# A change to a kernel

A Trainium2 kernel in raw Bass. Each change is traced through the code before it is run; then its result is given, and at the end why.

## The inputs

From the reference program:

~~~python
kernel_name = 'mk_seq_preln_d2_jaxref_r8_1499e8'
~~~

The reference program's inputs, by name, type and shape:

~~~text
L0_attn_hidden_states: float32 [4, 1024, 128]
L0_attn_wq: float32 [128, 128]
L0_attn_bq: float32 [128]
L0_attn_wk: float32 [128, 128]
L0_attn_bk: float32 [128]
L0_attn_wv: float32 [128, 128]
L0_attn_bv: float32 [128]
L0_attn_wo: float32 [128, 128]
L0_attn_bo: float32 [128]
L0_attn_wfq: float32 [128, 128]
L0_attn_bfq: float32 [128]
L0_attn_wfg: float32 [128, 128]
L0_attn_bfg: float32 [128]
L0_attn_up: float32 [16, 1, 8]
L0_attn_uz: float32 [16, 1, 8]
L0_ffn_gate_w: float32 [64, 128]
L0_ffn_gate_b: float32 [64]
L0_ffn_w1: float32 [64, 88, 128]
L0_ffn_w2: float32 [64, 128, 88]
L0_ffn_w3: float32 [64, 88, 128]
L0_ffn_ws1: float32 [176, 128]
L0_ffn_ws2: float32 [128, 176]
L0_ffn_ws3: float32 [176, 128]
L1_attn_ln1_g: float32 [128]
L1_attn_ln1_b: float32 [128]
L1_attn_wq: float32 [128, 128]
L1_attn_wk: float32 [128, 128]
L1_attn_wv: float32 [128, 128]
L1_attn_wo: float32 [128, 128]
L1_attn_bo: float32 [128]
L1_attn_ln2_g: float32 [128]
L1_attn_ln2_b: float32 [128]
L1_attn_w_ff1: float32 [128, 512]
L1_attn_b_ff1: float32 [512]
L1_attn_w_ff2: float32 [512, 128]
L1_attn_b_ff2: float32 [128]
L1_attn_w_d: float32 [128, 128]
L1_attn_b_d: float32 [128]
L1_ffn_router_w: float32 [8, 128]
L1_ffn_gate_w: float32 [8, 128, 256]
L1_ffn_gate_b: float32 [8, 256]
L1_ffn_up_w: float32 [8, 128, 256]
L1_ffn_up_b: float32 [8, 256]
L1_ffn_down_w: float32 [8, 256, 128]
L1_ffn_down_b: float32 [8, 128]
~~~

## The kernel

This version passes the check below. Parts that the changes do not touch are left out, as marked.

~~~python
from contextlib import ExitStack
import concourse.bass as bass
from concourse import mybir
F32 = mybir.dt.float32
F32R = mybir.dt.float32r
BF16 = mybir.dt.bfloat16
I32 = mybir.dt.int32
U32 = mybir.dt.uint32
ALU = mybir.AluOpType
ACT = mybir.ActivationFunctionType
X_AXIS = mybir.AxisListType.X
P = 128
D = 128
B, S = 4, 1024
NT = B * S // P
TB = S // P
H0, DH0 = 16, 8
GH = 4
NG = H0 // GH
R = 32
EPS = 1e-5
START = 1
def stand_alone(eng):
    eng.nop(nofuse=True)
class Steps:
    def __init__(self, eng, sem, base=0, alone=False):
        self.eng, self.sem, self.base, self.alone, self.n = eng, sem, base, alone, 0
    def done(self, ins):
        ins.then_inc(self.sem, 1)
        self.n += 1
    def settle(self):
        self.eng.wait_ge(self.sem, self.base + self.n)
        if self.alone:
            stand_alone(self.eng)
    def do(self, ins):
        self.done(ins)
        self.settle()
def project_batches(nc, t, sem, ps):
    ctx = ExitStack()
    with ctx:
        def sb(name, shape, dt=F32):
            return ctx.enter_context(nc.sbuf_tensor(name, shape, dt))
# ... lines 43 to 49 left out
        mv = sb("mv", [P, TB, 2])
# ... lines 51 to 53 left out
        xT = sb("xT", [P, S])
# ... lines 55 to 62 left out
        X, qkv, gco = t["X"], t["qkv"], t["gco"]
        loaded, own, rst, trd, act, pe = (sem(n) for n in (
# ... lines 65 to 85 left out
        DVE_STEPS = TB + 11
        ACT_STEPS = 2 + 1 + 2 + 1
        PE_STEPS = 5
# ... lines 89 to 136 left out
        def _(a):
            a.wait_ge(loaded, N_LOADED)
            with a.Fori(0, B) as b:
# ... lines 140 to 142 left out
                for c in range(2):
                    a.wait_ge(pe, b * PE_STEPS + 2)
                    s.done(a.activation(qT[:, c * 512:(c + 1) * 512], ps[2 + c][:], ACT.Identity,
                                        bias=cols[:, 0:1]))
                a.wait_ge(pe, b * PE_STEPS + 4)
                a.wait_ge(own, 3 + b * DVE_STEPS + TB + 5)
                for c in range(2):
                    s.done(a.activation(cT[:, c * 512:(c + 1) * 512], ps[2 + c][:], ACT.Tanh,
                                        bias=cbias[:, 1:2]))
# ... lines 152 to 186 left out
def attend(nc, t, sem, ps):
    ctx = ExitStack()
    with ctx:
        def sb(name, shape, dt=F32):
            return ctx.enter_context(nc.sbuf_tensor(name, shape, dt))
# ... lines 192 to 203 left out
        mx, rowmax = sb("mx", [P, TB, GH, 2]), sb("rowmax", [P, TB, GH])
# ... lines 205 to 225 left out
        FIRST = sorted(halves(0, "Q", 0) + halves(0, "K", 0) + maxima(0.1, 0) + halves(5.2, "Q", 1)
# ... lines 227 to 240 left out
        NF, NE = len(FIRST), len(batch_events(False))
        NFD, NED = by_dve(FIRST), by_dve(batch_events(False))
        assert NE % NB == 0
        class Events:
# ... lines 245 to 250 left out
            def bank(self, n):
# ... lines 252 to 255 left out
        def _(sp):
# ... lines 257 to 260 left out
            rows = t["ybuf"].rearrange("(p n) d -> p (n d)", p=P)
# ... lines 262 to 269 left out
        def _(pool):
# ... lines 271 to 286 left out
            def build(b, u):
# ... lines 288 to 291 left out
                part = lambda w: qkv[:, tiles, w * D + g * R:w * D + (g + 1) * R]\
# ... lines 293 to 329 left out
        def _(e):
            def turned(b, kind, u, c):
                return START + (b * NG + u) * 4 + (2 if kind == "K" else 0) + c + 1
            def event(b, ev, n):
                _, kind, u, at = ev.events[n]
                bank = ev.bank(n)
# ... lines 336 to 405 left out
            first = Events(FIRST)
# ... lines 407 to 412 left out
        def _(a):
            def operands(b, ev, n):
                _, kind, u, c = ev.events[n]
                bank, half = ev.bank(n), slice(c * 512, (c + 1) * 512)
# ... lines 417 to 442 left out
            first = Events(FIRST)
# ... lines 444 to 450 left out
        def _(dve):
# ... lines 452 to 454 left out
            def event(b, ev, n):
                _, kind, u, at = ev.events[n]
                bank = ev.bank(n)
# ... lines 458 to 489 left out
            first = Events(FIRST)
# ... lines 491 to 495 left out
CH = 4
NC = NT // CH
E0, K0, CAP, I0 = 64, 6, 64, 88
SI = 2 * I0
ROW = 2 * D
N_TOK = B * S
# ... lines 502 to 507 left out
    s.do(dve.scalar_tensor_tensor(out=tmp[:, 0, :], in0=tmp[:, 0, :], scalar=0.25, in1=tmp[:, 0, :],
                                  op0=ALU.mult, op1=ALU.mult))
    s.do(dve.tensor_tensor(mv[:, 1, :], tmp[:, 0, :], tmp[:, 1, :], ALU.add))
STATS_STEPS = 7
def output_projection(nc, t, sem, ps):
    ctx = ExitStack()
    with ctx:
        def sb(name, shape, dt=F32):
            return ctx.enter_context(nc.sbuf_tensor(name, shape, dt))
# ... lines 517 to 520 left out
        X, att, mv = t["X"], t["att"], t["mv"]
        loaded, biased, taken, turned, turned_sb, proj, added, own, varr = (sem("p3_" + n) for n in (
# ... lines 523 to 557 left out
                        last = e.transpose(ps[i][:, k * P:(k + 1) * P], ctile[:, i, k, :], t["ident"][:])
# ... lines 559 to 580 left out
def gate_and_shared(nc, t, sem, ps):
    ctx = ExitStack()
    with ctx:
        def sb(name, shape, dt=F32):
            return ctx.enter_context(nc.sbuf_tensor(name, shape, dt))
# ... lines 586 to 591 left out
        mx, den = sb("gmx", [P, 2, CH]), sb("gden", [P, 2, CH])
        sc = sb("gsc", [P, CH, E0])
        sel, rep, mask = sb("sel", [P, CH, E0]), sb("rep", [P, CH, E0]), sb("mask", [P, CH, E0])
# ... lines 595 to 598 left out
        hid = sb("hid", [I0, 2, 2 * CH * P])
        X, mv, keys = t["X"], t["mv"], t["keys"]
        (loaded, norm, turned, turned_sb, up, sil, hrd, down, gat, ex, own, kt, stored, ysum) = (
            sem("p4_" + n) for n in ("loaded", "x_normed", "turned", "turned_copied", "up_done", "silu_done",
                                     "hidden_ready", "down_done", "gate_done", "exp_done", "dve_steps",
                                     "keys_turned", "rows_stored", "z_added"))
        block = ctx.enter_context(nc.Block())
        rows = t["rows"].rearrange("(c k p) r -> c p k r", k=CH, p=P)
        DVE_STEPS = 9 + 3 * CH
        FIRST = 2
# ... lines 609 to 623 left out
        def _(a):
            with a.Fori(0, NC // 2) as c2:
                for i in range(2):
# ... lines 627 to 633 left out
                    a.activation(silu[:], t["bank23"][0:I0, :], ACT.Silu).then_inc(sil, 1)
        @block.tensor
        def _(e):
            e.wait_ge(loaded, 16 * 6)
            with e.Fori(0, NC // 2) as c2:
                for i in range(2):
# ... lines 640 to 643 left out
                    last.then_inc(turned, 1)
# ... lines 645 to 662 left out
                    last.then_inc(down, 1)
                    e.wait_ge(own, FIRST + (c + 1) * DVE_STEPS)
# ... lines 665 to 669 left out
        def _(dve):
            dve.wait_ge(loaded, 16 * 6)
# ... lines 672 to 680 left out
            with dve.Fori(0, NC // 2) as c2:
                for i in range(2):
                    c = 2 * c2 + i
                    s = Steps(dve, own, FIRST + c * DVE_STEPS, alone=True)
                    dve.wait_ge(stored, START + 16 * c)
# ... lines 686 to 688 left out
                    bc = lambda ap: ap.unsqueeze(2).broadcast_to([P, CH, E0])
# ... lines 690 to 692 left out
                    dve.wait_ge(sil, c + 1)
                    dve.tensor_tensor(hid[:, i, :], silu[:], t["bank45"][0:I0, :], ALU.mult).then_inc(hrd, 1)
                    dve.wait_ge(ex, c + 1)
# ... lines 696 to 714 left out
                    dve.wait_ge(down, c + 1)
                    xc = X[:, bass.ds(c * CH, CH), :]
                    dve.tensor_tensor(xc, xc, ps[6][:].rearrange("p (k d) -> p k d", k=CH),
                                      ALU.add).then_inc(ysum, 1)
                    dve.wait_ge(kt, START + c + 1)
                    dve.tensor_copy(keys[:, bass.ds(c * CH * P, CH * P)], ps[7][0:E0, :]).then_inc(t["keys_in"], 1)
            dve.wait_ge(t["keys_in"], NC)
def pick_slots(nc, t, sem, ps):
    ctx = ExitStack()
    with ctx:
        def sb(name, shape, dt=F32):
            return ctx.enter_context(nc.sbuf_tensor(name, shape, dt))
# ... lines 727 to 729 left out
        first = sb("firstk", [P, CAP])
# ... lines 731 to 734 left out
        own, turned = sem("p5_dve_steps"), sem("p5_turned")
        block = ctx.enter_context(nc.Block())
        @block.vector
        def _(dve):
# ... lines 739 to 750 left out
            dve.wait_ge(turned, 1)
# ... lines 752 to 759 left out
        def _(e):
            e.wait_ge(own, t["pick_steps"] - 5)
            e.transpose(ps[0][0:CAP, 0:E0], found[:], t["ident"][0:E0, 0:E0]).then_inc(turned, 1)
def routed_experts(nc, t, sem, ps):
    ctx = ExitStack()
    with ctx:
        def sb(name, shape, dt=F32):
            return ctx.enter_context(nc.sbuf_tensor(name, shape, dt))
        GT = 4
        NGR = E0 // 2 // GT
        EG = 2 * GT
# ... lines 771 to 777 left out
        xT = sb("xgT", [P, GT * P])
        silu = sb("silu5", [I0, GT * P])
        hid = sb("hid5", [I0, GT * P])
        sr = sb("scorerank", [P, GT, 2])
        dst = sb("dstf", [P, GT])
        wl, ixr, gth, turned, turned_sb, up, sil, hrd, down, own, sct, yrd = (sem("p6_" + n) for n in (
# ... lines 784 to 786 left out
        DVE_STEPS = EG + 4
        tok, full, gidx = t["tok"], t["full"], t["gidx"]
        @block.sync
        def _(sp):
            for counter in (down, yrd, hrd):
                sp.sem_inc(counter, START)
            with sp.Fori(0, NGR // 2) as g2:
                for i in range(2):
                    g = 2 * g2 + i
                    sp.wait_ge(down, START + g)
                    sp.dma_start(w1[:, i, :], t["w1T"][:, bass.ds(g * EG * I0, EG * I0)]).then_inc(wl, 16)
                    sp.dma_start(w3[:, i, :], t["w3T"][:, bass.ds(g * EG * I0, EG * I0)]).then_inc(wl, 16)
                    sp.dma_start(w2[:, i, :], t["w2T"][:, bass.ds(g * EG * D, EG * D)]).then_inc(wl, 16)
        @block.gpsimd
        def _(pool):
# ... lines 802 to 809 left out
            with pool.Fori(0, NGR // 2) as g2:
                for i in range(2):
# ... lines 812 to 814 left out
                    pool.tensor_copy(sidx[i][:], gidx[:, bass.ds(g * GT, GT)]).then_inc(ixr, 1)
# ... lines 816 to 827 left out
        def _(a):
            with a.Fori(0, NGR // 2) as g2:
                for i in range(2):
                    g = 2 * g2 + i
                    a.wait_ge(turned, g + 1)
                    a.activation(xT[:], ps[0][:], ACT.Copy).then_inc(turned_sb, 1)
                    a.wait_ge(up, g + 1)
                    a.activation(silu[:], ps[1][0:I0, :], ACT.Silu).then_inc(sil, 1)
        @block.tensor
        def _(e):
            with e.Fori(0, NGR // 2) as g2:
                for i in range(2):
# ... lines 840 to 843 left out
                    last.then_inc(turned, 1)
# ... lines 845 to 859 left out
                    last.then_inc(down, 1)
        @block.vector
        def _(dve):
            with dve.Fori(0, NGR // 2) as g2:
                for i in range(2):
# ... lines 865 to 883 left out
                    dve.wait_ge(sil, g + 1)
                    dve.tensor_tensor(hid[:], silu[:], ps[2][0:I0, :], ALU.mult).then_inc(hrd, 1)
                    dve.wait_ge(down, START + g + 1)
                    dve.tensor_tensor(yo[i][:], ps[3][:].rearrange("p (k d) -> p k d", k=GT),
                                      sr[:, :, 0].unsqueeze(2).broadcast_to([P, GT, D]),
                                      ALU.mult).then_inc(yrd, 1)
H1, DH1 = 4, 32
FF = 4 * D
E1, F1 = 8, 256
KSCALE = DH1 ** -0.25
def rstd_of(pool, t, own, steps, ready):
    pool.wait_ge(own, steps)
    pool.tensor_tensor(t["mv"][:, 1, :], t["mv"][:, 1, :], t["neg_half"][:, 0:NT], ALU.pow).then_inc(ready, 1)
def normalise_chunk(dve, out, src, mv, c):
    for k in range(CH):
        tile = c * CH + k
        last = dve.tensor_scalar(out[:, k, :], src[:, tile, :], mv[:, 0, bass.ds(tile, 1)],
                                 mv[:, 1, bass.ds(tile, 1)], ALU.subtract, ALU.mult)
    return last
def combine(nc, t, sem, ps):
    ctx = ExitStack()
    with ctx:
        def sb(name, shape, dt=F32):
            return ctx.enter_context(nc.sbuf_tensor(name, shape, dt))
# ... lines 908 to 910 left out
        X, XO, mv = t["X"], t["XO"], t["mv"]
        ld, summed, added, stat, own, var1, nrm = (sem("p7_" + n) for n in (
# ... lines 913 to 916 left out
        def _(sp):
            for counter in (summed,):
                sp.sem_inc(counter, START)
            with sp.Fori(0, NC // 2) as c2:
                for i in range(2):
                    c = 2 * c2 + i
                    sp.wait_ge(summed, START + c)
                    sp.dma_start(yk[:, i, :, :], y[c]).then_inc(ld, 16)
# ... lines 925 to 930 left out
        def _(dve):
            with dve.Fori(0, NC // 2) as c2:
                for i in range(2):
                    c = 2 * c2 + i
                    dve.wait_ge(ld, (c + 1) * 16)
# ... lines 936 to 941 left out
                    dve.tensor_tensor(xc, xc, ysum[:], ALU.add).then_inc(added, 1)
                    dve.wait_ge(added, c + 1)
                    for k in range(CH):
                        dve.bn_stats(stats[:, c * CH + k, :], X[:, c * CH + k, :]).then_inc(stat, 1)
# ... lines 946 to 948 left out
            with dve.Fori(0, NC) as c:
                normalise_chunk(dve, XO[:, bass.ds(c * CH, CH), :], X, mv, c).then_inc(nrm, 1)
                dve.wait_ge(nrm, c + 1)
# ... lines 952 to 955 left out
def linear_attention(nc, t, sem, ps):
    ctx = ExitStack()
    with ctx:
        def sb(name, shape, dt=F32):
            return ctx.enter_context(nc.sbuf_tensor(name, shape, dt))
        CB = TB // CH
# ... lines 962 to 975 left out
        XO, mv = t["XO"], t["mv"]
        ld, own, nrm, act, pe, biased, stat, rst, own2 = (sem("p8_" + n) for n in (
# ... lines 978 to 980 left out
        DVE_STEPS, ACT_STEPS, PE_STEPS = 6 * CB + 5 + 2, 4 * CB + 1 + 2, 4 * CB + 4
        @block.sync
        def _(sp):
            for dst, n in ((wk[:], "l1_wk"), (wqv[:, 0:D], "l1_wq"), (wqv[:, D:2 * D], "l1_wv"),
                           (wo[:], "l1_wo"), (block32[:], "block32")):
                sp.dma_start(dst, t[n]).then_inc(ld, 16)
            sp.dma_start(bo[:], t["l1_bo"].partition_broadcast(P)).then_inc(ld, 16)
            for i, n in enumerate(("ln1_g", "ln1_b")):
                sp.dma_start(lncol[:, i:i + 1], t[n].rearrange("(p a) -> p a", a=1)).then_inc(ld, 16)
        LOADED = 16 * 8
        @block.gpsimd
        def _(pool):
            pool.wait_ge(ld, LOADED)
            with pool.Fori(0, B) as b:
                pool.wait_ge(nrm, (b + 1) * CB)
# ... lines 996 to 1001 left out
        def _(e):
            e.wait_ge(ld, LOADED)
            with e.Fori(0, B) as b:
                a0, d0 = b * ACT_STEPS, b * DVE_STEPS
                for c in range(CB):
                    e.wait_ge(nrm, b * CB + c + 1)
# ... lines 1008 to 1041 left out
                e.wait_ge(own, d0 + DVE_STEPS)
        @block.scalar
        def _(a):
            a.wait_ge(ld, LOADED)
# ... lines 1046 to 1069 left out
        def _(dve):
            dve.wait_ge(ld, LOADED)
            with dve.Fori(0, B) as b:
                a0, p0 = b * ACT_STEPS, b * PE_STEPS
                s = Steps(dve, own, b * DVE_STEPS)
                for c in range(CB):
                    normalise_chunk(dve, h[:, c, :, :], XO, mv, b * CB + c).then_inc(nrm, 1)
                for c in range(CB):
# ... lines 1078 to 1083 left out
                    for j in range(2):
                        v = ps[2 + j][:].rearrange("p (k w h d) -> p k w h d", k=2, w=2, h=H1)
                        for k in range(2):
                            m = qm[:, (2 * j + k) * H1:(2 * j + k + 1) * H1]
                            last = dve.tensor_tensor(
                                qs[:, 2 * j + k, :].rearrange("p (h d) -> p h d", h=H1), v[:, k, 0, :, :],
                                m.unsqueeze(2).broadcast_to([P, H1, DH1]), ALU.subtract)
# ... lines 1091 to 1095 left out
                    s.done(dve.tensor_tensor(qs[:].rearrange("p k (h d) -> p (k h) d", h=H1), q4,
                                             qd[:].unsqueeze(2).broadcast_to([P, CH * H1, DH1]), ALU.mult))
# ... lines 1098 to 1101 left out
                s.do(dve.tensor_scalar(km[:, 1:2], km[:, 0:1], -KSCALE, None, ALU.mult))
# ... lines 1103 to 1106 left out
                s.do(dve.scalar_tensor_tensor(out=cmat[:], in0=ps[5][:, 0:D], scalar=krec[:],
                                              in1=block32[:], op0=ALU.mult, op1=ALU.mult))
                dve.wait_ge(pe, p0 + 4 * CB + 4)
                dve.wait_ge(biased, b + 1)
                for c in range(CB):
                    xc = XO[:, bass.ds(b * TB + c * CH, CH), :]
                    s.done(dve.tensor_tensor(xc, xc, ps[6 + c][:].rearrange("p (k d) -> p k d", k=CH),
                                             ALU.add))
# ... lines 1115 to 1117 left out
                assert s.n == DVE_STEPS, (s.n, DVE_STEPS)
            dve.wait_ge(stat, NT)
            finish_stats(dve, Steps(dve, own2), stats, mv, tmp, NT)
def feed_forward(nc, t, sem, ps):
    ctx = ExitStack()
    with ctx:
        def sb(name, shape, dt=F32):
            return ctx.enter_context(nc.sbuf_tensor(name, shape, dt))
        NF = FF // P
        wf1, wf2, wd = sb("wf1", [P, FF]), sb("wf2", [P, NF, D]), sb("wd", [P, D])
        lncol, bf1 = sb("ln2col", [P, 2]), sb("bf1", [P, NF])
        bf2, bd = sb("bf2", [P, D]), sb("bd", [P, D])
        h, hT = sb("h2", [P, 2, CH, D]), sb("h2T", [P, CH * P])
        f = sb("f2", [P, NF, CH * P])
        y, yT = sb("y2", [P, CH, D]), sb("y2T", [P, CH * P])
        yb = sb("yb2", [P, 2, CH, D])
        stats, tmp = sb("stats9", [P, NT, 6]), sb("tmp9", [P, 2, NT])
        X, XO, mv = t["X"], t["XO"], t["mv"]
        ld, nrm, turned, hts, f1, gl, f2, ysum, yturned, yts, d1, xs, stat, own, rst, yb_r, xb_r = (
            sem("p9_" + n) for n in (
                "loaded", "normed", "turned", "turned_copied", "ff1_done", "gelu_done", "ff2_done",
                "y_summed", "y_turned", "y_copied", "wd_done", "x_added", "stats", "dve_steps",
                "rstd_ready", "y_biased", "x_biased"))
        block = ctx.enter_context(nc.Block())
        @block.sync
        def _(sp):
            for counter in (ysum, yts, xs, gl, f2, turned, yturned):
                sp.sem_inc(counter, START)
            for dst, n in ((wf1[:], "w_ff1"), (wd[:], "w_d")):
                sp.dma_start(dst, t[n]).then_inc(ld, 16)
            sp.dma_start(wf2[:], t["w_ff2"].rearrange("(f p) d -> p f d", p=P)).then_inc(ld, 16)
            sp.dma_start(bf1[:], t["b_ff1"]).then_inc(ld, 16)
            sp.dma_start(bf2[:], t["b_ff2"].partition_broadcast(P)).then_inc(ld, 16)
# ... lines 1151 to 1156 stand in the diff
            pool.wait_ge(ld, LOADED)
            with pool.Fori(0, NC // 2) as c2:
                for i in range(2):
                    c = 2 * c2 + i
                    cs = bass.ds(c * CH, CH)
                    pool.wait_ge(ysum, START + c)
                    pool.tensor_tensor(yb[:, i, :, :], XO[:, cs, :],
# ... lines 1164 to 1169 stand in the diff
        def _(e):
            e.wait_ge(ld, LOADED)
            def back(c):
                e.wait_ge(gl, START + (c + 1) * NF)
                e.wait_ge(ysum, START + c)
                for k in range(CH):
                    for n in range(NF):
                        last = e.matmul(ps[5][:, k * D:(k + 1) * D], f[:, n, k * P:(k + 1) * P], wf2[:, n, :],
                                        start=(n == 0), stop=(n == NF - 1))
                last.then_inc(f2, 1)
                e.wait_ge(ysum, START + c + 1)
                e.wait_ge(yts, START + c)
                for k in range(CH):
                    last = e.transpose(ps[6][:, k * P:(k + 1) * P], y[:, k, :], t["ident"][:])
                last.then_inc(yturned, 1)
                e.wait_ge(yts, START + c + 1)
# ... lines 1186 to 1190 left out
            with e.Fori(0, NC // 2) as c2:
                for i in range(2):
                    c = 2 * c2 + i
                    e.wait_ge(nrm, c + 1)
                    for k in range(CH):
                        last = e.transpose(ps[0][:, k * P:(k + 1) * P], h[:, i, k, :], t["ident"][:])
                    last.then_inc(turned, 1)
                    e.wait_ge(hts, c + 1)
                    for n in range(NF):
                        e.wait_ge(gl, START + c * NF + n)
# ... lines 1201 to 1204 left out
        def _(a):
            a.wait_ge(ld, LOADED)
            with a.Fori(0, NC) as c:
                a.wait_ge(turned, START + c + 1)
                a.activation(hT[:], ps[0][:], ACT.Identity, bias=lncol[:, 1:2],
                             scale=lncol[:, 0:1]).then_inc(hts, 1)
                a.wait_ge(f2, START + c)
                for n in range(NF):
                    a.wait_ge(f1, c * NF + n + 1)
                    a.activation(f[:, n, :], ps[1 + n][:], ACT.Gelu_apprx_tanh,
                                 bias=bf1[:, n:n + 1]).then_inc(gl, 1)
                a.wait_ge(yturned, START + c + 1)
                a.activation(yT[:], ps[6][:], ACT.Copy).then_inc(yts, 1)
        @block.vector
        def _(dve):
            with dve.Fori(0, NC // 2) as c2:
                for i in range(2):
                    c = 2 * c2 + i
                    dve.wait_ge(turned, START + c)
                    normalise_chunk(dve, h[:, i, :, :], XO, mv, c).then_inc(nrm, 1)
                    dve.wait_ge(f2, START + c + 1)
                    dve.wait_ge(yb_r, c + 1)
                    dve.wait_ge(yturned, START + c)
                    dve.tensor_tensor(y[:], ps[5][:].rearrange("p (k d) -> p k d", k=CH), yb[:, i, :, :],
                                      ALU.add).then_inc(ysum, 1)
                    dve.wait_ge(d1, c + 1)
                    dve.wait_ge(xb_r, c + 1)
                    xc = X[:, bass.ds(c * CH, CH), :]
                    dve.tensor_tensor(xc, xc, ps[7][:].rearrange("p (k d) -> p k d", k=CH),
                                      ALU.add).then_inc(xs, 1)
                    dve.wait_ge(xs, START + c + 1)
                    for k in range(CH):
# ... lines 1237 to 1408 stand in the diff
            return c.enter_context(nc.sbuf_tensor(name, shape, dt))
        def sem(name):
            return ctx.enter_context(nc.semaphore(name))
        psum = ctx.enter_context(nc.psum_tensor("psum", [P, 4096], F32))
        ps = [psum[:, i * 512:(i + 1) * 512] for i in range(8)]
        t["tp"] = t["bank01"] = psum[:, 0:1024]
        t["bank23"], t["bank45"], t["tp2"] = psum[:, 1024:2048], psum[:, 2048:3072], psum[:, 3072:4096]
        t["scores"] = psum[:, 0:2048].rearrange("p (a b c) -> p a b c", a=2, b=2)
        ident = sb("ident", [P, P])
        t["X"] = sb("X", [P, NT, D])
        t["mv"] = sb("mv_all", [P, 2, NT])
        t["neg_half"] = sb("neg_half", [P, NT])
        t["stat_sem"], t["keys_in"] = sem("p3_stats"), sem("p4_keys_in")
        consts = sem("constants")
        with nc.Block() as block:
            @block.sync
            def _(sp):
                sp.dma_start(ident[:], t["ident"]).then_inc(consts, 16)
# ... lines 1427 to 1430 left out
        t["ident"] = ident
        with ExitStack() as c:
            t["qkv"] = sb("qkv", [P, NT, 3 * D], F32, c)
            t["att"] = t["qkv"][:, :, 0:D]
            with ExitStack() as c2:
                t["gco"] = sb("gco", [P, NT, 2, H0], F32, c2)
                project_batches(nc, t, sem, ps)
                attend(nc, t, sem, ps)
            output_projection(nc, t, sem, ps)
        with ExitStack() as c:
            for n, dt in (("slotv", F32), ("tok", F32), ("full", F32), ("gidx", I32)):
                t[n] = sb(n, [P, E0 // 2], dt, c)
            with ExitStack() as c2:
                t["keys"] = sb("keys", [E0, N_TOK], F32, c2)
                gate_and_shared(nc, t, sem, ps)
                pick_slots(nc, t, sem, ps)
            routed_experts(nc, t, sem, ps)
# ... lines 1448 to 1453 stand in the diff
    u = np.arange(S, dtype=np.float64) - S // 2
    u2_low = np.mod(u * u, 128)
    one = np.ones(S)
    krows = np.stack([u * u - u2_low, u2_low, u * u - u2_low, u2_low, u, u, -one, -one], -1)
    part = np.arange(P)
    return {
        "ident": np.eye(P, dtype=np.float32),
        "kconst": np.ascontiguousarray(krows.reshape(TB, P, 8).transpose(1, 0, 2).astype(np.float32)),
        "hmask": (part[:, None] // DH0 == np.arange(H0)[None]).astype(np.float32),
        "block32": (part[:, None] // DH1 == part[None] // DH1).astype(np.float32),
        "tokv": (N_TOK - P * np.arange(NT)[None] - part[:, None]).astype(np.float32),
    }
def kernel(**inputs):
    import numpy as np
    import concourse.bacc as bacc
    from concourse.bass_utils import run_bass_kernel_spmd
# ... lines 1470 to 1490 left out
    for n in ("gate_b", "up_b"):
        arrays[n + "1"] = f1[n].reshape(E1 * F1 // P, P).T
# ... lines 1493 to 1496 left out
    t["rows"] = nc.dram_tensor("token_rows", (N_TOK, ROW), F32, kind="Internal").ap()
    t["ybuf"] = nc.dram_tensor("pick_rows", (N_TOK * K0, D), F32, kind="Internal").ap()
# ... lines 1499 to 1501 left out
~~~

## The check

Each version is built for the chip and then run in the instruction-level simulator with its race detector on. The run must end, and the outputs must be finite and agree with the reference within bounds. A version can fail by a data race, a semaphore race, a deadlock, NaN or inf, wrong values, a read of memory that it has not written, or a refusal by the build. The simulator fills memory that was never written with NaN and refuses most reads of bytes that still belong to an earlier tile.

## Change 1, to the kernel above

~~~diff
--- before.py
+++ after.py
@@ -1151,6 +1151,7 @@
             sp.dma_start(bd[:], t["b_d"].partition_broadcast(P)).then_inc(ld, 16)
             for i, n in enumerate(("ln2_g", "ln2_b")):
                 sp.dma_start(lncol[:, i:i + 1], t[n].rearrange("(p a) -> p a", a=1)).then_inc(ld, 16)
+            t["w7"]["load"](sp)
         LOADED = 16 * 8
         @block.gpsimd
         def _(pool):
@@ -1164,6 +1165,7 @@
                                        bf2[:].unsqueeze(1).broadcast_to([P, CH, D]), ALU.add).then_inc(yb_r, 1)
                     pool.tensor_tensor(X[:, cs, :], X[:, cs, :],
                                        bd[:].unsqueeze(1).broadcast_to([P, CH, D]), ALU.add).then_inc(xb_r, 1)
+            t["w7"]["do_split"](pool)
             rstd_of(pool, t, own, STATS_STEPS, rst)
             pool.wait_ge(rst, 1)
         @block.tensor
@@ -1237,172 +1239,254 @@
                         dve.bn_stats(stats[:, c * CH + k, :], X[:, c * CH + k, :]).then_inc(stat, 1)
             dve.wait_ge(stat, NT)
             finish_stats(dve, Steps(dve, own), stats, mv, tmp, NT)
+def chunks(eng, body):
+    body(0, 0, True, False)
+    with eng.Fori(0, NC // 2 - 1) as c2:
+        for i in range(2):
+            body(2 * c2 + 1 + i, (1 + i) % 2, False, False)
+    body(NC - 1, 1, False, True)
+def expert_weights(nc, t, sb, sem):
+    NF = F1 // P
+    w = {n: sb(n, [P, E1, F1]) for n in ("gate7", "up7")}
+    for n in ("gate7", "up7"):
+        w[n + "_high"], w[n + "_low"] = sb(n + "h", [P, E1, F1], F32R), sb(n + "l", [P, E1, F1], F32R)
+    w["down7"] = sb("down7", [P, E1, NF, D])
+    w["loaded"], w["split_high"], w["split"] = (sem("w7_" + n) for n in ("loaded", "high_parts", "low_parts"))
+    def load(sp):
+        for dst, n in (("gate7", "gate_w1"), ("up7", "up_w1")):
+            sp.dma_start(w[dst][:], t[n].rearrange("e d f -> d e f")).then_inc(w["loaded"], 16)
+        sp.dma_start(w["down7"][:].rearrange("p e n d -> p (e n) d"),
+                     t["down_w1"].rearrange("e (n p) d -> p (e n) d", p=P)).then_inc(w["loaded"], 16)
+    def split(pool):
+        pool.wait_ge(w["loaded"], 48)
+        for n in ("gate7", "up7"):
+            pool.tensor_copy(w[n + "_high"][:], w[n][:]).then_inc(w["split_high"], 1)
+        pool.wait_ge(w["split_high"], 2)
+        for n in ("gate7", "up7"):
+            pool.tensor_tensor(w[n + "_low"][:], w[n][:], w[n + "_high"][:].bitcast(F32), ALU.subtract)\
+                .then_inc(w["split"], 1)
+        pool.wait_ge(w["split"], 2)
+    w["load"], w["do_split"] = load, split
+    return w
 def experts_of_two(nc, t, sem, ps):
     ctx = ExitStack()
     with ctx:
         def sb(name, shape, dt=F32):
             return ctx.enter_context(nc.sbuf_tensor(name, shape, dt))
         NF = F1 // P
+        w = t["w7"]
+        wdn = w["down7"]
+        gate, upw = ([w[n + "_high"], w[n + "_low"]] for n in ("gate7", "up7"))
         rw = sb("rw", [P, E1])
-        wg, wu = sb("wg7", [P, E1, F1]), sb("wu7", [P, E1, F1])
-        wdn = sb("wdn7", [P, E1, NF, D])
         bg, bu = sb("bg7", [P, E1, NF]), sb("bu7", [P, E1, NF])
         bdn = sb("bdn7", [E1, D])
-        xf, xT = sb("xf7", [P, 2, CH, D]), sb("xf7T", [P, 2, CH * P])
+        xf, xT = sb("xf7", [P, CH, D]), sb("xf7T", [P, CH * P])
+        xh, xl = sb("xf7h", [P, 2, CH * P], F32R), sb("xf7l", [P, 2, CH * P], F32R)
         sc, rep, top = sb("sc7", [P, CH, E1]), sb("rep7", [P, CH, E1]), sb("top7", [P, CH, 8])
-        prob, mx, pw = sb("prob7", [P, CH, E1]), sb("mx7", [P, CH]), sb("pw7", [P, CH, E1])
+        prob, mx, pw = sb("prob7", [P, CH, E1]), sb("mx7", [P, CH]), sb("pw7", [P, 2, CH, E1])
         pT = sb("pT7", [E1, CH * P])
         sil = sb("sil7", [P, 2, CH * P])
         hid = sb("hid7", [P, 2, NF, CH * P])
         acc = sb("acc7", [P, 2, CH, D])
         X, mv = t["X"], t["mv"]
-        ld, nrm, turned, xts, own, ex, rt, pt, ptr, db, gu, sl, hd, dn, ac, st = (sem("p10_" + n) for n in (
-            "loaded", "normed", "turned", "turned_copied", "dve_steps", "exp_done", "routed", "p_turned", "p_copied",
-            "bias_done", "gate_up_done", "silu_done", "hidden_ready", "down_done", "accumulated", "stored"))
+        ld, nrm, turned, xts, xls, own, ex, rt, pt, ptr, db, ini, gu, sl, hd, dn, ac, st = (
+            sem("p10_" + n) for n in (
+                "loaded", "normed", "turned", "turned_copied", "low_ready", "dve_steps", "exp_done", "routed",
+                "p_turned", "p_copied", "bias_done", "acc_begun", "gate_up_done", "silu_done",
+                "hidden_ready", "down_done", "accumulated", "stored"))
         block = ctx.enter_context(nc.Block())
         DVE_STEPS = 12 + 2 * CH
         UN = E1 * NF
+        ADDS = E1 * CH
         out = t["out"].rearrange("b (n k p) d -> (b n) p k d", k=CH, p=P)
         @block.sync
         def _(sp):
-            for counter in (hd, turned, st):
+            for counter in (hd, turned, st, ac, ini, rt):
                 sp.sem_inc(counter, START)
             sp.dma_start(rw[:], t["router_wT"]).then_inc(ld, 16)
-            for dst, n in ((wg, "gate_w1"), (wu, "up_w1")):
-                sp.dma_start(dst[:], t[n].rearrange("e d f -> d e f")).then_inc(ld, 16)
-            sp.dma_start(wdn[:].rearrange("p e n d -> p (e n) d"),
-                         t["down_w1"].rearrange("e (n p) d -> p (e n) d", p=P)).then_inc(ld, 16)
             for dst, n in ((bg, "gate_b1"), (bu, "up_b1")):
-                sp.dma_start(dst[:].rearrange("p e n -> p (e n)"),
-                             t[n]).then_inc(ld, 16)
+                sp.dma_start(dst[:].rearrange("p e n -> p (e n)"), t[n]).then_inc(ld, 16)
             sp.dma_start(bdn[:], t["down_b1"]).then_inc(ld, 16)
             with sp.Fori(0, NC // 2) as c2:
                 for i in range(2):
                     c = 2 * c2 + i
-                    sp.wait_ge(ac, (c + 1) * (E1 * CH + 1))
+                    sp.wait_ge(ac, START + (c + 1) * ADDS)
                     sp.dma_start(out[c], acc[:, i, :, :]).then_inc(st, 16)
             sp.wait_ge(st, START + 16 * NC)
-        LOADED = 16 * 7
+        LOADED = 16 * 4
         @block.tensor
         def _(e):
             e.wait_ge(ld, LOADED)
-            with e.Fori(0, NC // 2) as c2:
-                for i in range(2):
-                    c = 2 * c2 + i
-                    e.wait_ge(nrm, c + 1)
-                    for k in range(CH):
-                        last = e.transpose(ps[0][:, k * P:(k + 1) * P], xf[:, i, k, :], t["ident"][:])
-                    last.then_inc(turned, 1)
-                    e.wait_ge(xts, c + 1)
-                    for k in range(CH):
-                        last = e.matmul(ps[1][:, k * E1:(k + 1) * E1], xT[:, i, k * P:(k + 1) * P], rw[:],
-                                        start=True, stop=True)
-                    last.then_inc(rt, 1)
-                    def down(x):
-                        e.wait_ge(hd, START + c * UN + (x + 1) * NF)
-                        e.wait_ge(ac, c * (E1 * CH + 1) + 1 + x * CH)
-                        for k in range(CH):
-                            for n in range(NF):
-                                last = e.matmul(ps[7][:, k * D:(k + 1) * D],
-                                                hid[:, x % 2, n, k * P:(k + 1) * P], wdn[:, x, n, :],
-                                                start=(n == 0), stop=(n == NF - 1))
-                        last.then_inc(dn, 1)
-                    for x in range(E1):
-                        for n in range(NF):
-                            u = x * NF + n
-                            e.wait_ge(hd, START + c * UN + max(u - 1, 0))
-                            e.matmul(ps[2 + 2 * (u % 2)][:], wg[:, x, n * P:(n + 1) * P], xT[:, i, :],
-                                     start=True, stop=True)
-                            e.matmul(ps[3 + 2 * (u % 2)][:], wu[:, x, n * P:(n + 1) * P], xT[:, i, :],
-                                     start=True, stop=True).then_inc(gu, 1)
-                        if x == 0:
-                            e.wait_ge(own, (c + 1) * DVE_STEPS)
-                            stand_alone(e)
-                            for k in range(CH):
-                                last = e.transpose(ps[6][0:E1, k * P:(k + 1) * P], pw[:, k, :], t["ident"][:])
-                            last.then_inc(pt, 1)
-                            e.wait_ge(ptr, c + 1)
-                            for k in range(CH):
-                                last = e.matmul(ps[7][:, k * D:(k + 1) * D], pT[:, k * P:(k + 1) * P], bdn[:],
-                                                start=True, stop=True)
-                            last.then_inc(db, 1)
-                        if x:
-                            down(x - 1)
-                    down(E1 - 1)
-                    e.wait_ge(ac, (c + 1) * (E1 * CH + 1))
+            def turn(c, i):
+                e.wait_ge(nrm, c + 1)
+                e.wait_ge(ini, START + c)
+                for k in range(CH):
+                    last = e.transpose(ps[0][:, k * P:(k + 1) * P], xf[:, k, :], t["ident"][:])
+                last.then_inc(turned, 1)
+            def router(c, i):
+                e.wait_ge(xts, 2 * c + 1)
+                for k in range(CH):
+                    last = e.matmul(ps[1][:, k * E1:(k + 1) * E1], xT[:, k * P:(k + 1) * P], rw[:],
+                                    start=True, stop=True)
+                last.then_inc(rt, 1)
+            def turn_weights(c, i):
+                e.wait_ge(own, (c + 1) * DVE_STEPS)
+                stand_alone(e)
+                for k in range(CH):
+                    last = e.transpose(ps[6][0:E1, k * P:(k + 1) * P], pw[:, i, k, :], t["ident"][:])
+                last.then_inc(pt, 1)
+            def bias(c, i):
+                e.wait_ge(ptr, c + 1)
+                e.wait_ge(xts, 2 * c + 2)
+                for k in range(CH):
+                    last = e.matmul(ps[0][:, k * D:(k + 1) * D], pT[:, k * P:(k + 1) * P], bdn[:],
+                                    start=True, stop=True)
+                last.then_inc(db, 1)
+            def down(c, x):
+                e.wait_ge(hd, START + c * UN + (x + 1) * NF)
+                e.wait_ge(ac, START + c * ADDS + x * CH)
+                for k in range(CH):
+                    for n in range(NF):
+                        last = e.matmul(ps[7][:, k * D:(k + 1) * D], hid[:, x % 2, n, k * P:(k + 1) * P],
+                                        wdn[:, x, n, :], start=(n == 0), stop=(n == NF - 1))
+                last.then_inc(dn, 1)
+            def body(c, i, first, last_chunk):
+                for x in range(E1):
+                    for n in range(NF):
+                        u = x * NF + n
+                        if u == 0:
+                            e.wait_ge(xls, c + 1)
+                        e.wait_ge(hd, START + c * UN + max(u - 1, 0))
+                        for bank, wt in ((2, gate), (3, upw)):
+                            terms = ((0, xh), (0, xl), (1, xh))
+                            for j, (part, rows) in enumerate(terms):
+                                m = e.matmul(ps[bank + 2 * (u % 2)][:], wt[part][:, x, n * P:(n + 1) * P],
+                                             rows[:, i, :], start=(j == 0), stop=(j == len(terms) - 1))
+                        m.then_inc(gu, 1)
+                        if not last_chunk:
+                            if u == 2:
+                                turn(c + 1, 1 - i)
+                            elif u == 4:
+                                router(c + 1, 1 - i)
+                            elif u == 12:
+                                turn_weights(c + 1, 1 - i)
+                            elif u == 14:
+                                bias(c + 1, 1 - i)
+                    if x:
+                        down(c, x - 1)
+                    elif not first:
+                        down(c - 1, E1 - 1)
+                if last_chunk:
+                    down(c, E1 - 1)
+            for step in (turn, router, turn_weights, bias):
+                step(0, 0)
+            chunks(e, body)
         @block.scalar
         def _(a):
             a.wait_ge(ld, LOADED)
-            with a.Fori(0, NC // 2) as c2:
-                for i in range(2):
-                    c = 2 * c2 + i
-                    a.wait_ge(turned, START + c + 1)
-                    a.activation(xT[:, i, :], ps[0][:], ACT.Copy).then_inc(xts, 1)
-                    a.wait_ge(own, c * DVE_STEPS + 2)
-                    a.activation(prob[:], sc[:], ACT.Exp).then_inc(ex, 1)
-                    for u in range(UN):
-                        a.wait_ge(gu, c * UN + u + 1)
-                        a.wait_ge(hd, START + c * UN + max(u - 1, 0))
-                        a.activation(sil[:, u % 2, :], ps[2 + 2 * (u % 2)][:], ACT.Silu,
-                                     bias=bg[:, u // NF, u % NF:u % NF + 1]).then_inc(sl, 1)
+            def turned_rows(c, i):
+                a.wait_ge(turned, START + c + 1)
+                a.wait_ge(rt, START + c)
+                a.activation(xT[:], ps[0][:], ACT.Copy).then_inc(xts, 1)
+                a.activation(xh[:, i, :], ps[0][:], ACT.Copy).then_inc(xts, 1)
+            def exponentials(c):
+                a.wait_ge(own, c * DVE_STEPS + 2)
+                a.activation(prob[:], sc[:], ACT.Exp).then_inc(ex, 1)
+            def body(c, i, first, last_chunk):
+                for u in range(UN):
+                    a.wait_ge(gu, c * UN + u + 1)
+                    a.wait_ge(hd, START + c * UN + max(u - 1, 0))
+                    a.activation(sil[:, u % 2, :], ps[2 + 2 * (u % 2)][:], ACT.Silu,
+                                 bias=bg[:, u // NF, u % NF:u % NF + 1]).then_inc(sl, 1)
+                    if not last_chunk:
+                        if u == 2:
+                            turned_rows(c + 1, 1 - i)
+                        elif u == 7:
+                            exponentials(c + 1)
+            turned_rows(0, 0)
+            exponentials(0)
+            chunks(a, body)
         @block.vector
         def _(dve):
             dve.wait_ge(ld, LOADED)
-            with dve.Fori(0, NC // 2) as c2:
-                for i in range(2):
-                    c = 2 * c2 + i
-                    s = Steps(dve, own, c * DVE_STEPS, alone=True)
+            def bc(ap):
+                return ap.unsqueeze(2).broadcast_to([P, CH, E1])
+            def route(c, i, u, first=False):
+                at = {1: 0, 4: 0, 6: 0, 9: 2, 10: 5, 11: 5 + CH, 12: 7 + CH, 13: 7 + 2 * CH}
+                s = Steps(dve, own, c * DVE_STEPS + at.get(u, 0), alone=True)
+                if u == 1:
                     dve.wait_ge(turned, START + c)
-                    normalise_chunk(dve, xf[:, i, :, :], X, mv, c).then_inc(nrm, 1)
-                    dve.wait_ge(rt, c + 1)
+                    normalise_chunk(dve, xf, X, mv, c).then_inc(nrm, 1)
+                elif u == 4:
+                    dve.wait_ge(xts, 2 * c + 2)
+                    dve.tensor_tensor(xl[:, i, :], xT[:], xh[:, i, :].bitcast(F32), ALU.subtract)\
+                        .then_inc(xls, 1)
+                elif u == 6:
+                    dve.wait_ge(rt, START + c + 1)
                     lg = ps[1][:, 0:CH * E1].rearrange("p (k e) -> p k e", k=CH)
-                    bc = lambda ap: ap.unsqueeze(2).broadcast_to([P, CH, E1])
                     s.do(dve.reduce_max(mx[:], lg, X_AXIS))
                     s.do(dve.tensor_tensor(sc[:], lg, bc(mx[:]), ALU.subtract))
+                elif u == 9:
                     dve.wait_ge(ex, c + 1)
                     s.do(dve.reduce_sum(mx[:], prob[:], X_AXIS))
                     s.do(dve.reciprocal(mx[:], mx[:]))
                     s.do(dve.tensor_tensor(prob[:], prob[:], bc(mx[:]), ALU.mult))
+                elif u == 10:
                     for k in range(CH):
                         s.done(dve.max(top[:, k, :], prob[:, k, :]))
                     s.settle()
+                elif u == 11:
                     s.do(dve.tensor_tensor(mx[:], top[:, :, 0], top[:, :, 1], ALU.add))
                     s.done(dve.tensor_scalar(mx[:], mx[:], 1e-9, None, ALU.add))
+                elif u == 12:
                     s.do(dve.memset(top[:, :, 2:8], 3.0e38))
                     for k in range(CH):
                         s.done(dve.match_replace(rep[:, k, :], top[:, k, :], prob[:, k, :], -3.0e38))
                     s.settle()
+                elif u == 13:
                     s.done(dve.tensor_tensor(rep[:], rep[:], prob[:], ALU.not_equal))
                     s.do(dve.reciprocal(mx[:], mx[:]))
-                    s.do(dve.tensor_tensor(pw[:], prob[:], rep[:], ALU.mult))
-                    s.do(dve.tensor_tensor(pw[:], pw[:], bc(mx[:]), ALU.mult))
-                    assert s.n == DVE_STEPS, s.n
-                    n_acc = c * (E1 * CH + 1)
-                    def add_expert(x):
-                        dve.wait_ge(dn, c * E1 + x + 1)
-                        for k in range(CH):
-                            dve.wait_ge(ac, n_acc + 1 + x * CH)
-                            dve.scalar_tensor_tensor(out=acc[:, i, k, :], in0=ps[7][:, k * D:(k + 1) * D],
-                                                     scalar=pw[:, k, x:x + 1], in1=acc[:, i, k, :],
-                                                     op0=ALU.mult, op1=ALU.add).then_inc(ac, 1)
-                    for x in range(E1):
-                        for n in range(NF):
-                            u = x * NF + n
-                            dve.wait_ge(sl, c * UN + u + 1)
-                            dve.scalar_tensor_tensor(out=hid[:, x % 2, n, :], in0=ps[3 + 2 * (u % 2)][:],
-                                                     scalar=bu[:, x, n:n + 1], in1=sil[:, u % 2, :],
-                                                     op0=ALU.add, op1=ALU.mult).then_inc(hd, 1)
-                        if x == 0:
-                            dve.wait_ge(pt, c + 1)
-                            dve.tensor_copy(pT[:], ps[6][0:E1, :]).then_inc(ptr, 1)
-                            dve.wait_ge(db, c + 1)
-                            dve.wait_ge(st, START + 16 * c)
-                            dve.tensor_tensor(acc[:, i, :, :], X[:, bass.ds(c * CH, CH), :],
-                                              ps[7][:].rearrange("p (k d) -> p k d", k=CH),
-                                              ALU.add).then_inc(ac, 1)
-                        if x:
-                            add_expert(x - 1)
-                    add_expert(E1 - 1)
+                    s.do(dve.tensor_tensor(pw[:, i, :, :], prob[:], rep[:], ALU.mult))
+                    s.do(dve.tensor_tensor(pw[:, i, :, :], pw[:, i, :, :], bc(mx[:]), ALU.mult))
+                elif u == 14:
+                    dve.wait_ge(pt, c + 1)
+                    dve.tensor_copy(pT[:], ps[6][0:E1, :]).then_inc(ptr, 1)
+                elif u == 15:
+                    dve.wait_ge(db, c + 1)
+                    if not first:
+                        dve.wait_ge(st, START + 16 * (c - 1))
+                    dve.tensor_tensor(acc[:, i, :, :], X[:, bass.ds(c * CH, CH), :],
+                                      ps[0][:].rearrange("p (k d) -> p k d", k=CH),
+                                      ALU.add).then_inc(ini, 1)
+            def add_expert(c, i, x):
+                dve.wait_ge(dn, c * E1 + x + 1)
+                for k in range(CH):
+                    if x:
+                        dve.wait_ge(ac, START + c * ADDS + (x - 1) * CH + k + 1)
+                    else:
+                        dve.wait_ge(ini, START + c + 1)
+                    dve.scalar_tensor_tensor(out=acc[:, i, k, :], in0=ps[7][:, k * D:(k + 1) * D],
+                                             scalar=pw[:, i, k, x:x + 1], in1=acc[:, i, k, :],
+                                             op0=ALU.mult, op1=ALU.add).then_inc(ac, 1)
+            def body(c, i, first, last_chunk):
+                for x in range(E1):
+                    for n in range(NF):
+                        u = x * NF + n
+                        dve.wait_ge(sl, c * UN + u + 1)
+                        dve.scalar_tensor_tensor(out=hid[:, x % 2, n, :], in0=ps[3 + 2 * (u % 2)][:],
+                                                 scalar=bu[:, x, n:n + 1], in1=sil[:, u % 2, :],
+                                                 op0=ALU.add, op1=ALU.mult).then_inc(hd, 1)
+                        if not last_chunk:
+                            route(c + 1, 1 - i, u)
+                    if x:
+                        add_expert(c, i, x - 1)
+                    elif not first:
+                        add_expert(c - 1, 1 - i, E1 - 1)
+                if last_chunk:
+                    add_expert(c, i, E1 - 1)
+            for u in range(UN):
+                route(0, 0, u, first=True)
+            chunks(dve, body)
 def network(nc, t):
     with ExitStack() as ctx:
         def sb(name, shape, dt=F32, c=ctx):
@@ -1448,6 +1532,7 @@
         t["XO"] = sb("XO", [P, NT, D])
         combine(nc, t, sem, ps)
         linear_attention(nc, t, sem, ps)
+        t["w7"] = expert_weights(nc, t, sb, sem)
         feed_forward(nc, t, sem, ps)
         experts_of_two(nc, t, sem, ps)
 def constants(np):
~~~

### Trace

1. The diff, hunk by hunk.
 - feed_forward sync queue: adds `t["w7"]["load"](sp)`, three DMAs on `w7_loaded`.
 - feed_forward Pool queue: adds `do_split` before `rstd_of`.
 - `chunks`: peels chunk 0 and chunk 7 and loops over 1..6.
 - `expert_weights`: buffers gate7, up7, their F32R high and low parts, and down7; semaphores loaded, split_high, split.
 - `experts_of_two` buffers: xf and xT become single, xh and xl are new F32R pairs, pw becomes a pair. New semaphores are xls and ini; START now also covers ac, ini, rt.
 - PE: three F32R terms per product; turn, router, turn_weights, bias of chunk c+1 are placed at u = 2, 4, 12, 14; the bias product moves from ps[7] to ps[0].
 - ACT: turned_rows at u = 2, exponentials at u = 7.
 - DVE: routing is cut into pieces at u = 1, 4, 6, 9, 10, 11, 12, 13, 14, 15, with bases in the table `at`.
 - network: creates w7 before feed_forward.

2. Space. Each [P, 8, 256] buffer takes 8192 B per partition; six of them plus down7 (8192 B) make 57344 B. X and XO add 32768 B, and the feed_forward buffers about 29 KiB. The total is far under the roughly 208 KiB usable that the Trainium skill gives. Closed.

3. Loading and splitting. `pool.wait_ge(w["loaded"], 48)` asks for all 3 * 16 increments, so no partial DMA count can pass it. The low parts are formed after `pool.wait_ge(w["split_high"], 2)`, and the block ends after `pool.wait_ge(w["split"], 2)`. gate7, up7 and down7 are therefore written, under those names, before the expert block. Pool touches SBUF only. `ld` stays at its own 16 * 8, because w7 has its own semaphore.

4. F32R operands. Both operands of each new matmul are F32R tensors: `wt[part]` is written by Pool, `xh` by an ACT Copy, `xl` by a DVE subtract. The products are high*high, high*low and low*high, with start on j = 0 and stop on j = 2 in one bank, 512 columns wide. The dropped low*low term is small. Nothing printed makes this wrong.

5. Loop parity. NC = 8. The loop gives c = 1 with slot 1, c = 2 with slot 0, ..., c = 6 with slot 0, then body(7, 1). Slot = c mod 2 throughout. Closed.

6. ps[0] sharing. turn(c+1) waits `ini` at START + c + 1, met after DVE has read chunk c's bias product. bias(c) waits `xts` at 2c + 2, after both ACT reads of ps[0]. Closed. For xT, ACT waits `rt` at START + c, so the previous router has read it. DVE's xl read is covered because PE waits `xls` at c + 1 before unit 0 of body(c), hence before the next `turned`.

7. acc and st. route(c, u = 15) waits `st` at START + 16 * (c - 1), meaning stores 0..c-2. Store c-1 is issued only after add_expert(c-1, 7), which comes later, in body(c). No later DMA can fill that count. The prologue skips the wait for chunk 0, whose slot is fresh. Closed.

8. DVE step counts, CH = 4, DVE_STEPS = 20, chunk 0 in the prologue.
 - u = 6: base 0, reduce_max and subtract, own reaches 2.
 - u = 9: base 2, three steps, own 5.
 - u = 10: base 5, four max, `s.settle()` waits 9.
 - u = 11: base 9, add and tensor_scalar, own 11 once complete.
 - u = 12: base 7 + CH = 11. The memset is step 12 and the four match_replace are steps 13 to 16; settle waits 16.
 - u = 13: the table says `13: 7 + 2 * CH`, which is 15. The true count is already 16.
 Is the difference harmless, and does the total still come out at 20? The true steps at u = 13 are not_equal 17, reciprocal 18, mult 19, mult 20. The total is 20, so PE's `own` wait is exact. The waits inside the piece are one short.

9. The short waits followed through.
 - After the reciprocal, `self.base + self.n` = 17. This is met when not_equal is complete, which is all the first mult needs for `rep`.
 - `s.do(dve.tensor_tensor(pw[:, i, :, :], prob[:], rep[:], ALU.mult))` is step 19, but its settle waits 15 + 3 = 18, met by the reciprocal alone.
 - The next instruction, `s.do(dve.tensor_tensor(pw[:, i, :, :], pw[:, i, :, :], bc(mx[:]), ALU.mult))`, reads and rewrites pw.
 Does anything else order step 19's write before that read? Only `stand_alone`, a sequencer nop. The Trainium skill's VectorE page says that a same-engine read after write is not made safe by the DRAIN. No other wait lies between the two. The read of pw is unordered after its write, first in `route(0, 0, 13)` of the prologue and again for every chunk. This is a data race independent of schedule.

10. Prologue progress. PE runs turn, router, turn_weights (own at 20) and bias; ACT runs turned_rows and exponentials (own at 2); DVE runs all pieces with no unit waits. All of these are met, so the prologue reaches u = 13 and the racing pair.

11. Body progress, c = 0. turn(1) after unit 2 needs nrm from DVE u = 1: met. router(1) after unit 4 needs xts 3, from ACT after unit 2: met. DVE u = 9 needs ex from ACT u = 7, which needs own 22 from DVE u = 6: met.
 turn_weights(1) after unit 12 does `e.wait_ge(own, (c + 1) * DVE_STEPS)` = 40. Steps 37 to 40 are issued by route(1, 1, 13), which DVE reaches only after `dve.wait_ge(sl, c * UN + u + 1)` = 14. ACT needs gu 14 for that, and PE posts gu 14 with the matmuls of unit 13, behind turn_weights in its own queue. PE waits on DVE, DVE on ACT, ACT on PE: a cycle, certain in body(0).

12. bias(1) at u = 14 waits `ptr` from DVE u = 14, which needs only gu 15, posted before it. That placement would be sound; only turn_weights at 12 closes a cycle.

13. Weighing. Two faults are certain. The pw race is met in the prologue, before body(0) begins; the cycle stops the machine at unit 12 of body(0). A race detector active during the run meets the race on pw first. Should races be reported only after a completed run, the deadlock would be seen instead. The forecast is a data race on pw, with deadlock as the runner-up.

Verdict before the run: it fails with a data race (chance of passing: 2 in 100).

### Result

The version failed with a data race.

~~~text
RaceCondition: Single-core race (core 0)
READ(pw7) without proper synchronization with prior op WRITE(pw7) which is DVE instruction #2209, but this READ is only synchronized with DVE instructions through #2208.
Prior Instruction I-12162 : DVE TensorTensor out=[dt.float32@pw7_set:[[64, 128], [1, 32]]] in=[dt.float32@prob7_set:[[32, 128], [1, 32]], dt.float32@rep7_set:[[32, 128], [1, 32]]] op=AluOpType.mult  update:S[p10_dve_steps]++1
Current Instruction I-12165 : DVE TensorTensor out=[dt.float32@pw7_set:[[64, 128], [1, 32]]] in=[dt.float32@pw7_set:[[64, 128], [1, 32]], dt.float32@mx7_set:[[4, 128], [1, 4], [0, 8]]] op=AluOpType.mult  update:S[p10_dve_steps]++1
~~~

## Trying a fix

Steps 8 and 9 found it: DVE #2209 is step 19, I-12162 writing `pw7`, and I-12165 reads it with only #2208, the reciprocal, awaited. The last base must be `8 + 2 * CH`. Step 11's cycle also needs `turn_weights` behind unit 13, ahead of `bias` at 14.

~~~diff
--- before.py
+++ after.py
@@ -1369,5 +1369,5 @@
                             elif u == 4:
                                 router(c + 1, 1 - i)
-                            elif u == 12:
+                            elif u == 13:
                                 turn_weights(c + 1, 1 - i)
                             elif u == 14:
@@ -1413,5 +1413,5 @@
                 return ap.unsqueeze(2).broadcast_to([P, CH, E1])
             def route(c, i, u, first=False):
-                at = {1: 0, 4: 0, 6: 0, 9: 2, 10: 5, 11: 5 + CH, 12: 7 + CH, 13: 7 + 2 * CH}
+                at = {1: 0, 4: 0, 6: 0, 9: 2, 10: 5, 11: 5 + CH, 12: 7 + CH, 13: 8 + 2 * CH}
                 s = Steps(dve, own, c * DVE_STEPS + at.get(u, 0), alone=True)
                 if u == 1:
~~~

With base 16 the waits in the last piece become 18, 19 and 20, so each `pw` write is awaited and the total stays 20. Behind unit 13, PE has posted `gu` 14, so ACT and DVE can reach `own` 40; `bias` then needs only `gu` 15 and `pt`. No space or semaphore count changes. The body loop never ran, so a hidden ordering fault or the accuracy of the three F32R terms remains the risk. Chance of passing: 87 in 100.

The patched version passed the check.

The run confirms that the program ends with right values and no reported race; the patched version was not run on a chip. The patch cures the fault and keeps the three-term products and the spread routing; only `turn_weights` runs one unit later. No run tested its move alone. The forecast's "needs only `gu` 15 and `pt`" is too narrow: `bias` also does `e.wait_ge(xts, 2 * c + 2)`, met earlier by ACT after unit 2.

## Why change 1 failed

The rule that decides the case is in the Trainium skill's VectorE page: the DRAIN does not make a same-engine read after write safe without a semaphore, and stale reads were measured. No DVE operation stands between the two multiplies, and `stand_alone` is only a nop. A chip can be harmed too (not run). Before the change one `Steps` object counted a chunk's routing without a break, so its waits could not fall behind.

The trace in hindsight. Steps 8 and 9 decided it. Step 12 is false in "which needs only gu 15": DVE at `u == 14` also does `dve.wait_ge(pt, c + 1)`, which PE meets only through `turn_weights`. The deadlock of step 11 is real by the code, but no run showed it. The patched version lacks it, since `turn_weights` moves to 13 and `bias` stays at 14. Step 13 left open which fault is reported; the result settles that as the race.

To carry over. When a sequence of semaphore-counted steps is cut into pieces with hand-written bases, add up the increments before each piece and compare them with its base. A correct total at the end does not show that the waits inside are right.
